# Rescheduling of the attention loop: output projection split into two halves, second-norm transposes deferred by one batch, and softmax exponentials, evacuations and residue copies reordered on the scalar and vector engines

A Trainium2 kernel in raw Bass, reviewed for correctness before it was run.

## The reference

~~~python
import numpy as np
import jax
import jax.numpy as jnp
def _softmax(x, axis=-1):
    return jax.nn.softmax(x, axis=axis)
def _gelu(x):
    return jax.nn.gelu(x, approximate=True)
def _silu(x):
    return jax.nn.silu(x)
def _sigmoid(x):
    return jax.nn.sigmoid(x)
def _layernorm(x, axis=-1, eps=1e-05):
    m = jnp.mean(x, axis=axis, keepdims=True)
    v = jnp.var(x, axis=axis, keepdims=True)
    return (x - m) / jnp.sqrt(v + eps)
def _scatter_add(tgt, idx, src, axis=0):
    return tgt.at[idx].add(src)
def _segment_sum(src, seg, n):
    return jax.ops.segment_sum(src, seg, n)
kernel_name = 'mk_xattn_ffn_d1_seqx_r4_265f0b'
def setup_inputs(seed: int=0):
    np.random.seed(seed)
    _w = jnp.asarray
    def _rec_inputs():
        import jax
        import jax.numpy as jnp
        _rk = jax.random.key(seed)
        x = 7.22e-05 + 1 * jax.random.normal(jax.random.fold_in(_rk, 1), (8, 112, 512), jnp.float32)
        _lenS = 112 - jax.random.randint(jax.random.fold_in(_rk, 7), (8,), 0, max(1, 112 // 4) + 1, jnp.int32)
        _lenS2 = 375 - jax.random.randint(jax.random.fold_in(_rk, 8), (8,), 0, max(1, 375 // 4) + 1, jnp.int32)
        _ctx_512P = jax.random.normal(jax.random.fold_in(_rk, 11), (8, 16, 128), jnp.float32)
        _ctx_512c = jax.random.dirichlet(jax.random.fold_in(_rk, 511), 0.3 * jnp.ones((16,), jnp.float32), (8, 375))
        _ctx_512t = jnp.einsum('bsk,bkd->bsd', _ctx_512c, _ctx_512P)
        _ctx_512t = _ctx_512t * jax.lax.rsqrt(jnp.mean(jnp.square(_ctx_512t)) + 1e-12) * 0.953939
        ctx_512 = -0.000514642 + 1.00011 * (_ctx_512t + 0.3 * jax.random.normal(jax.random.fold_in(_rk, 611), (8, 375, 128), jnp.float32))
        return (x, ctx_512)
    x, ctx_512 = _rec_inputs()
    def _L0_xattn_setup():
        import jax, jax.numpy as jnp
        import numpy as np
        B, S, H, NH, L = (2, 512, 512, 16, 128)
        HD = H // NH
        key = jax.random.key(seed)
        k1, k2, k3, k4, k5 = jax.random.split(key, 5)
        scale = 0.02
        return {'q': jax.random.normal(k1, (B, S, H), dtype=jnp.float32), 'latent_kv': jax.random.normal(k2, (B, S, L), dtype=jnp.float32), 'Wq': jax.random.normal(k3, (H, H), dtype=jnp.float32) * scale, 'Wkv_expand': jax.random.normal(k4, (2 * H, L), dtype=jnp.float32) * scale, 'Wout': jax.random.normal(k5, (H, H), dtype=jnp.float32) * scale}
    _L0_xattn_all = _L0_xattn_setup()
    _L0_xattn_in = {k: v for k, v in _L0_xattn_all.items() if k in ('Wq', 'Wkv_expand', 'Wout')}
    del _L0_xattn_all
    def _L0_ffn_setup():
        import jax, jax.numpy as jnp
        import numpy as np
        TOP_K = 2
        key = jax.random.key(seed)
        ks = jax.random.split(key, 6)
        B, S, H, F, E = (1, 512, 512, 352, 8)
        Fs = 2 * F
        std = jnp.float32(0.02)
        return {'hidden_states': jax.random.normal(ks[0], (B, S, H), jnp.float32), 'gate_weight': jax.random.normal(ks[1], (E, H), jnp.float32) * std, 'gate_up_weights': jax.random.normal(ks[2], (E, 2 * F, H), jnp.float32) * std, 'down_weights': jax.random.normal(ks[3], (E, H, F), jnp.float32) * std, 'shared_gate_up': jax.random.normal(ks[4], (2 * Fs, H), jnp.float32) * std, 'shared_down': jax.random.normal(ks[5], (H, Fs), jnp.float32) * std}
    _L0_ffn_all = _L0_ffn_setup()
    _L0_ffn_in = {k: v for k, v in _L0_ffn_all.items() if k in ('gate_weight', 'gate_up_weights', 'down_weights', 'shared_gate_up', 'shared_down')}
    del _L0_ffn_all
    return {'x': x, 'ctx_512': ctx_512, 'L0_xattn_Wq': _L0_xattn_in['Wq'], 'L0_xattn_Wkv_expand': _L0_xattn_in['Wkv_expand'], 'L0_xattn_Wout': _L0_xattn_in['Wout'], 'L0_ffn_gate_weight': _L0_ffn_in['gate_weight'], 'L0_ffn_gate_up_weights': _L0_ffn_in['gate_up_weights'], 'L0_ffn_down_weights': _L0_ffn_in['down_weights'], 'L0_ffn_shared_gate_up': _L0_ffn_in['shared_gate_up'], 'L0_ffn_shared_down': _L0_ffn_in['shared_down']}
def reference(x, ctx_512, L0_xattn_Wq, L0_xattn_Wkv_expand, L0_xattn_Wout, L0_ffn_gate_weight, L0_ffn_gate_up_weights, L0_ffn_down_weights, L0_ffn_shared_gate_up, L0_ffn_shared_down):
    import jax
    import jax.numpy as jnp
    def _L0_xattn_ref(q, latent_kv, Wq, Wkv_expand, Wout):
        import jax, jax.numpy as jnp
        import numpy as np
        B, S, H, NH, L = (2, 512, 512, 16, 128)
        HD = H // NH
        b, sq, _ = q.shape
        sk = latent_kv.shape[1]
        qp = q @ Wq.T
        kv = latent_kv @ Wkv_expand.T
        k, v = jnp.split(kv, 2, axis=-1)
        qh = qp.reshape(b, sq, NH, HD).transpose(0, 2, 1, 3)
        kh = k.reshape(b, sk, NH, HD).transpose(0, 2, 1, 3)
        vh = v.reshape(b, sk, NH, HD).transpose(0, 2, 1, 3)
        inv_sqrt_d = 1.0 / jnp.sqrt(jnp.float32(HD))
        scores = jnp.einsum('bhqd,bhkd->bhqk', qh, kh) * inv_sqrt_d
        causal = jnp.tril(jnp.ones((sq, sk), dtype=bool))
        scores = jnp.where(causal, scores, jnp.finfo(scores.dtype).min)
        attn = jax.nn.softmax(scores, axis=-1)
        out = jnp.einsum('bhqk,bhkd->bhqd', attn, vh)
        out = out.transpose(0, 2, 1, 3).reshape(b, sq, H)
        return out @ Wout.T
    def _L0_ffn_ref(hidden_states, gate_weight, gate_up_weights, down_weights, shared_gate_up, shared_down):
        import jax, jax.numpy as jnp
        import numpy as np
        TOP_K = 2
        B, S, H = hidden_states.shape
        E, twoF, _ = gate_up_weights.shape
        F = twoF // 2
        T = B * S
        x = hidden_states.reshape(T, H)
        logits = x @ gate_weight.T
        scores = jax.nn.softmax(logits, axis=-1)
        topk_w, topk_idx = jax.lax.top_k(scores, TOP_K)
        combine = jnp.zeros((T, E), x.dtype).at[jnp.arange(T)[:, None], topk_idx].add(topk_w)
        gu = jnp.einsum('th,efh->tef', x, gate_up_weights)
        act = jax.nn.silu(gu[..., :F]) * gu[..., F:]
        y = jnp.einsum('tef,te,ehf->th', act, combine, down_weights)
        Fs = shared_gate_up.shape[0] // 2
        sgu = x @ shared_gate_up.T
        sact = jax.nn.silu(sgu[:, :Fs]) * sgu[:, Fs:]
        y = y + sact @ shared_down.T
        return y.reshape(B, S, H)
    x = x + _L0_xattn_ref(_layernorm(x, axis=-1), ctx_512, L0_xattn_Wq, L0_xattn_Wkv_expand, L0_xattn_Wout)
    x = x + _L0_ffn_ref(_layernorm(x, axis=-1), L0_ffn_gate_weight, L0_ffn_gate_up_weights, L0_ffn_down_weights, L0_ffn_shared_gate_up, L0_ffn_shared_down)
    return x
_drawn_inputs = setup_inputs
def setup_inputs(seed=0):
    import zlib
    import numpy as np
    out = dict(_drawn_inputs(seed))
    spreads = {}
    factors = {'L0_xattn_Wq': 8.0,
     'L0_ffn_gate_weight': 5.505,
     'L0_ffn_gate_up_weights': 4.622,
     'L0_ffn_down_weights': 4.645,
     'L0_ffn_shared_gate_up': 3.661,
     'L0_ffn_shared_down': 3.662}
    for name, (base, spread) in spreads.items():
        noise = np.random.default_rng([zlib.crc32(name.encode()), seed]).standard_normal(out[name].shape)
        drawn = base * np.exp(spread * noise) if base else spread * noise
        out[name] = jnp.asarray(drawn.astype(out[name].dtype))
    for name, factor in factors.items():
        out[name] = (out[name] * factor).astype(out[name].dtype)
    return out
~~~

## The kernel before

This version passed the check below.

~~~python
import numpy as np
import concourse.bass as bass
from concourse import mybir
from concourse.alu_op_type import AluOpType as ALU
ACT = mybir.ActivationFunctionType
F32 = mybir.dt.float32
U32 = mybir.dt.uint32
I32 = mybir.dt.int32
F32R = mybir.dt.float32r
AX = mybir.AxisListType
P = 128
LN_EPS = 1e-5
MASKED = -3.0e38
class SbufMap:
    def __init__(self, nc):
        self.nc = nc
        self.at = -(-nc.sbuf_base // 32) * 32
    def region(self, nbytes):
        start, self.at = self.at, self.at + -(-nbytes // 32) * 32
        assert self.at <= self.nc.sbuf_usable_end, self.at
        return start
    def tensor(self, name, shape, dtype=F32):
        return self.inside([self.region(4 * int(np.prod(shape[1:]))), None], name, shape, dtype)
    def inside(self, cursor, name, shape, dtype=F32):
        nbytes = -(-4 * int(np.prod(shape[1:])) // 32) * 32
        t = self.nc.alloc_sbuf_tensor_at(name, shape, dtype, offset=cursor[0])
        cursor[0] += nbytes
        assert cursor[1] is None or cursor[0] <= cursor[1], name
        return t
def build(nc, x, ctxT, wqT, wkvT, woT, gateT, guT, dnT, sguT, sdnT, out):
    NB, SQ, H = x.shape
    L = ctxT.shape[0]
    C = H // P
    HD = 32
    NH = H // HD
    R = P // HD
    E = guT.shape[0]
    F = dnT.shape[1]
    FS = sdnT.shape[0]
    T = NB * SQ
    TOPK = 2
    NT = (TOPK * T + E * (P - 1)) // P
    FK = [(k, min(P, F - k)) for k in range(0, F, P)]
    FSK = [(k, min(P, FS - k)) for k in range(0, FS, P)]
    NQ = 4
    TQ = T // NQ
    BQ = NB // NQ
    SCALE = float(np.float32(1.0) / np.sqrt(np.float32(HD)))
    assert L == P and NT == 21 and NB == 8 and R == 4 and TQ == BQ * SQ
    m = SbufMap(nc)
    GU, DN = C * 2 * F, len(FK) * H
    w_exp_at = m.region(4 * E * (GU + DN))
    w_gu = nc.alloc_sbuf_tensor_at("w_gu", [P, E * GU], F32, offset=w_exp_at)
    w_dn = nc.alloc_sbuf_tensor_at("w_dn", [P, E * DN], F32, offset=w_exp_at + 4 * E * GU)
    w_shared_at = m.region(4 * (C * 2 * FS + len(FSK) * H))
    shared = [w_shared_at, m.at]
    w_sgu = m.inside(shared, "w_sgu", [P, C, 2 * FS])
    att2 = list(shared)
    w_sdn = m.inside(shared, "w_sdn", [P, len(FSK), H])
    xres = m.tensor("xres", [SQ, NB, H])
    x2nT_at = m.region(4 * C * T)
    x2nT = nc.alloc_sbuf_tensor_at("x2nT", [P, C, T], F32, offset=x2nT_at)
    ident = m.tensor("ident", [P, P])
    w_gate = m.tensor("w_gate", [P, C, E])
    small = [m.at, nc.sbuf_usable_end]
    BLK = 4
    NBLK = NB // BLK
    W = BLK * SQ
    att = [w_exp_at, w_shared_at]
    def loaded_and_split(name, shape):
        at = att[0]
        raw = m.inside(att, name, shape)
        lo = nc.alloc_sbuf_tensor_at(name + "_lo", shape, F32R, offset=at)
        return raw, (m.inside(att, name + "_hi", shape, F32R), lo)
    w_q, w_q2 = loaded_and_split("w_q", [P, C, H])
    w_kv, w_kv2 = loaded_and_split("w_kv", [P, 2 * H])
    w_o, w_o2 = loaded_and_split("w_o", [P, C, H])
    ctx, ctx2 = loaded_and_split("ctx", [P, NB, SQ])
    mask = m.inside(att, "mask", [SQ, C, SQ])
    xn = [m.inside(att, f"xn{i}", [SQ, H]) for i in range(2)]
    xnT = (m.inside(att, "xnT_hi", [P, C, W], F32R), m.inside(att, "xnT_lo", [P, C, W], F32R))
    qT = [m.inside(att, f"qT{i}", [P, C, W]) for i in range(NBLK)]
    kT = [m.inside(att, f"kT{i}", [P, C, W]) for i in range(NBLK)]
    v_sb = m.inside(att, "v_sb", [SQ, H])
    score = [m.inside(att2, f"score{r}", [SQ, C, SQ]) for r in range(R)]
    prob = [m.inside(att, f"prob{r}", [SQ, C, SQ]) for r in range(R)]
    probT = [m.inside(att, f"probT{r}", [SQ, C, SQ]) for r in range(R)]
    oT = (m.inside(att2, "oT_hi", [P, C, SQ], F32R), m.inside(att2, "oT_lo", [P, C, SQ], F32R))
    keep = [att[0], w_shared_at]
    keep_from = keep[0]
    x2n = m.inside(keep, "x2n", [SQ, H])
    x2n_all = m.inside(keep, "x2n_all", [SQ, NB, H])
    loop = [x2nT_at, x2nT_at + 4 * C * T]
    xsT = m.inside(loop, "xsT", [P, C, P])
    silu_e = m.inside(loop, "silu_e", [P, F])
    act_e = m.inside(loop, "act_e", [P, F])
    actT_e = m.inside(loop, "actT_e", [P, len(FK), P])
    y_sb = m.inside(loop, "y_sb", [P, H])
    gath = [w_shared_at, m.at]
    y_tok = m.inside(gath, "y_tok", [SQ, NB, TOPK, H])
    sb = lambda name, shape, dtype=F32: m.inside(small, name, shape, dtype)
    silu_s = [sb(f"silu_s{i}", [P, TQ]) for i in range(2)]
    actT_s = sb("actT_s", [P, len(FSK), TQ])
    xs_in = sb("xs_in", [P, H])
    zeros = xs_in
    negmax = sb("negmax", [SQ, R, C])
    rowsum = sb("rowsum", [SQ, R, C])
    rrow = sb("rrow", [SQ, R, C])
    bn1, mv1, var1, rstd1 = (sb(n, [SQ, NB, k]) for n, k in (("bn1", 6), ("mv1", 2), ("var1", 1), ("rstd1", 1)))
    bn2, mv2, var2, rstd2 = (sb(n, [SQ, NB, k]) for n, k in (("bn2", 6), ("mv2", 2), ("var2", 1), ("rstd2", 1)))
    minus_half = sb("minus_half", [SQ, 1])
    sb = lambda name, shape, dtype=F32: m.inside(keep, name, shape, dtype)
    tri = sb("tri", [SQ, SQ])
    ones = sb("ones", [SQ, P])
    down8 = sb("down8", [SQ, NB, E])
    below = sb("below", [P, E, E])
    thresh = sb("thresh", [P, E, T // P])
    tile_no = sb("tile_no", [1, NT, E])
    rt = lambda name: sb(name, [SQ, NB, E])
    logit, pexp, prb, eq, cand, oh1, oh2, prb2 = (rt(n) for n in "logit pexp prb eq cand oh1 oh2 prb2".split())
    rv = lambda name: sb(name, [SQ, NB])
    lmax, lsum, lrec, first1, first2 = (rv(n) for n in "lmax lsum lrec first1 first2".split())
    topw = m.inside(small, "topw", [SQ, TOPK, NB])
    picked = sb("picked", [SQ, NB + 1, E])
    before = sb("before", [SQ, NB + 1, E])
    count = sb("count", [P, E])
    overs = sb("over", [P, E, T // P])
    tiles = sb("tiles", [P, E])
    tilesb = sb("tilesb", [P, E, E])
    base = sb("base", [P, E])
    slot = rt("slot")
    slot1 = rt("slot1")
    slot2 = rt("slot2")
    slot_i = m.inside(small, "slot_i", [SQ, TOPK, NB], U32)
    started = sb("started", [1, NT, E])
    eid_f = sb("eid_f", [1, NT])
    eid = m.inside(small, "eid", [1, NT], I32)
    bank = [nc.alloc_psum_tensor(f"bank{i}", [P, 512], F32) for i in range(8)]
    S = bank[0:4]
    A, B, CC, D = bank[4:8]
    xs_dram = nc.dram_tensor("xs_dram", [NT * P, H], F32, kind="Internal")
    ys_dram = nc.dram_tensor("ys_dram", [NT * P, H], F32, kind="Internal")
    names = (
        "x0 xrest wq wkv wo wgate ctx sgu sdnw we "
        "const zt sel zero "
        "ctx_hi ctx_lo wkv_hi wkv_lo wq_hi wq_lo wo_hi wo_lo "
        "bs1 st1 rs1a rs1b xn T1 xnT_hi xnT_lo Q QT K KT V Vs "
        "S ms mask exp rr prob PT probT O oT_hi oT_lo "
        "op x1 bs2 st2 rs2a rs2b x2n cp T2 x2T "
        "lg rt rtc lexp trip rank pos scat "
        "sg ssil sact sdn sres "
        "xin Tx xsT eg esil eact Ta aT edn ey yst fin out").split()
    s = {n: nc.alloc_semaphore(f"s_{n}") for n in names}
    s_gat = [nc.alloc_semaphore(f"s_gat{b}") for b in range(NB)]
    def chunked(b, n=H):
        return b[0:SQ, 0:n]
    def wait_alone(eng, sem, value):
        eng.wait_ge(sem, value)
        eng.nop(nofuse=True)
    with nc.Block() as block:
        @block.sync
        def _(sp):
            sp.dma_start(ctx[:, :, :], ctxT[:, :, 0:SQ]).then_inc(s["ctx"], 16)
            sp.dma_start(xres[:, 0, :], x[0]).then_inc(s["x0"], 16)
            sp.dma_start(w_kv[:, :], wkvT).then_inc(s["wkv"], 16)
            sp.dma_start(xres[:, 1:NB, :], x[1:NB].rearrange("b q d -> q b d")).then_inc(s["xrest"], 16)
            sp.dma_start(w_q[:, :, :], wqT.rearrange("(c p) d -> p c d", p=P)).then_inc(s["wq"], 16)
            sp.dma_start(w_o[:, :, :], woT.rearrange("(c p) d -> p c d", p=P)).then_inc(s["wo"], 16)
            sp.dma_start(w_gate[:, :, :], gateT).then_inc(s["wgate"], 16)
            sp.wait_ge(s["zt"], 1)
            sp.dma_start(xs_dram[:, :].rearrange("(n p) d -> p n d", p=P),
                         zeros[:, :].unsqueeze(1).to_broadcast([P, NT, H])).then_inc(s["zero"], 16)
            sp.dma_start(w_sgu[:, :, :], sguT).then_inc(s["sgu"], 16)
            def load_gu(e, sem):
                sp.dma_start(w_gu[:, e * GU:(e + 1) * GU], guT[e].rearrange("p c f -> p (c f)")).then_inc(sem, 16)
            def load_dn(e, sem):
                k2 = F // P * P
                at = w_dn[:, e * DN:(e + 1) * DN].rearrange("p (k d) -> p k d", d=H)
                sp.dma_start(at[:, 0:k2 // P, :],
                             dnT[e, 0:k2, :].rearrange("(k p) d -> p k d", p=P)).then_inc(sem, 16)
                sp.dma_start(at[0:F - k2, k2 // P, :], dnT[e, k2:F, :]).then_inc(sem, 16)
            n_early = sum(w_exp_at + 4 * (E * GU + (e + 1) * DN) <= keep_from for e in range(E))
            sp.wait_ge(s["op"], NB)
            whole = FS // P * P
            sp.dma_start(w_sdn[:, 0:whole // P, :],
                         sdnT[0:whole, :].rearrange("(k p) d -> p k d", p=P)).then_inc(s["sdnw"], 16)
            sp.dma_start(w_sdn[0:FS - whole, whole // P, :], sdnT[whole:FS, :]).then_inc(s["sdnw"], 16)
            for e in range(E):
                load_gu(e, s["we"])
            for e in range(n_early):
                load_dn(e, s["we"])
            sp.wait_ge(s["pos"], 3)
            sp.wait_ge(s["scat"], 16 * TOPK * NB)
            for e in range(n_early, E):
                load_dn(e, s["we"])
            def load_x(i):
                sp.dma_start(xs_in[:, :], xs_dram[bass.ds(i * P, P), :]).then_inc(s["xin"], 16)
            def store_y(i):
                sp.dma_start(ys_dram[bass.ds(i * P, P), :], y_sb[:, :]).then_inc(s["yst"], 16)
            load_x(0)
            sp.wait_ge(s["Tx"], 1)
            load_x(1)
            with sp.Fori(1, NT - 1) as i:
                sp.wait_ge(s["Tx"], i + 1)
                load_x(i + 1)
                sp.wait_ge(s["ey"], i)
                store_y(i - 1)
            for i in (NT - 2, NT - 1):
                sp.wait_ge(s["ey"], i + 1)
                store_y(i)
            for b in range(NB):
                sp.wait_ge(s["fin"], b + 1)
                sp.dma_start(out[b], xres[:, b, :]).then_inc(s["out"], 16)
            sp.wait_ge(s["out"], 16 * NB)
        @block.gpsimd
        def _(pool):
            cnt = [0]
            def own(ins):
                cnt[0] += 1
                ins.then_inc(s["sel"], 1)
                pool.wait_ge(s["sel"], cnt[0])
            own(pool.memset(ident[:, :], 0.0))
            pool.affine_select(out=ident[:, :], in_=ident[:, :], compare_op=ALU.not_equal, fill=1.0, base=0,
                               pattern=[[-1, P]], channel_multiplier=1).then_inc(s["const"], 1)
            pool.memset(minus_half[:, :], -0.5).then_inc(s["const"], 1)
            pool.memset(zeros[:, :], 0.0).then_inc(s["zt"], 1)
            own(pool.memset(mask[:, :, :], 0.0))
            pool.affine_select(out=mask[:, :, :], in_=mask[:, :, :], compare_op=ALU.is_ge, fill=MASKED, base=0,
                               pattern=[[0, C], [-1, SQ]], channel_multiplier=1).then_inc(s["const"], 1)
            pool.wait_ge(s["const"], 3)
            def rstd(n, stats, var, rs, mv, own_sem, done):
                pool.wait_ge(s[stats], n + 1)
                pool.tensor_scalar(var[:, n, :], mv[:, n, 1:2], LN_EPS, 1.0, ALU.add, ALU.mult).then_inc(s[own_sem], 1)
                pool.wait_ge(s[own_sem], n + 1)
                pool.tensor_tensor(rs[:, n, :], var[:, n, :], minus_half[:, :], ALU.pow).then_inc(s[done], 1)
            for n in range(NB):
                rstd(n, "st1", var1, rstd1, mv1, "rs1a", "rs1b")
            pool.wait_ge(s["wo"], 16)
            pool.tensor_copy(w_o2[0][:, :, :], w_o[:, :, :]).then_inc(s["wo_hi"], 1)
            pool.wait_ge(s["wo_hi"], 1)
            pool.tensor_tensor(w_o2[1][:, :, :], w_o[:, :, :], w_o2[0][:, :, :].bitcast(F32), ALU.subtract)\
                .then_inc(s["wo_lo"], 1)
            own(pool.memset(tri[:, :], 1.0))
            own(pool.affine_select(out=tri[:, :], in_=tri[:, :], compare_op=ALU.is_gt, fill=0.0, base=0,
                                   pattern=[[1, SQ]], channel_multiplier=-1))
            own(pool.memset(ones[:, :], 1.0))
            own(pool.iota(down8[:, :, :], [[0, NB], [-1, E]], base=E, channel_multiplier=0,
                          allow_small_or_imprecise_dtypes=True))
            own(pool.memset(below[:, :, :], 1.0))
            own(pool.affine_select(out=below[:, :, :], in_=below[:, :, :], compare_op=ALU.is_gt, fill=0.0, base=0,
                                   pattern=[[1, E], [-1, E]], channel_multiplier=0))
            own(pool.iota(thresh[:, :, :], [[0, E], [P, T // P]], base=0, channel_multiplier=0,
                          allow_small_or_imprecise_dtypes=True))
            own(pool.iota(tile_no[:, :, :], [[1, NT], [0, E]], base=0, channel_multiplier=0,
                          allow_small_or_imprecise_dtypes=True))
            pool.memset(before[:, 0:1, :], 0.0).then_inc(s["const"], 1)
            for n in range(NB):
                rstd(n, "st2", var2, rstd2, mv2, "rs2a", "rs2b")
                pool.wait_ge(s["x2n"], n + 1)
                pool.tensor_copy(x2n_all[:, n, :], x2n[:, :]).then_inc(s["cp"], 1)
            pool.wait_ge(s["zero"], 16)
            pool.wait_ge(s["cp"], NB)
            pool.wait_ge(s["pos"], 2)
            for b in range(NB):
                for k in range(TOPK):
                    pool.indirect_dma_start(
                        out=xs_dram[:, :], out_offset=bass.IndirectOffsetOnAxis(ap=slot_i[:, k, b:b + 1], axis=0),
                        in_=x2n_all[:, b, :], in_offset=None).then_inc(s["scat"], 16)
            pool.wait_ge(s["yst"], 16 * NT)
            for b in range(NB):
                for k in range(TOPK):
                    pool.indirect_dma_start(
                        out=y_tok[:, b, k, :], out_offset=None, in_=ys_dram[:, :],
                        in_offset=bass.IndirectOffsetOnAxis(ap=slot_i[:, k, b:b + 1], axis=0)).then_inc(s_gat[b], 16)
        @block.tensor
        def _(pe):
            def transposes(dst, src):
                for c in range(C):
                    ins = pe.transpose(dst[:, c * SQ:(c + 1) * SQ], src[:, c * P:(c + 1) * P], ident[0:SQ, 0:SQ])
                return ins
            def product(dst, terms):
                passes = [(a[i], b[j]) for a, b in terms for i, j in ((1, 0), (0, 1), (0, 0))]
                for n, (a, b) in enumerate(passes):
                    ins = pe.matmul(dst, a, b, start=n == 0, stop=n == len(passes) - 1)
                return ins
            def both(pair, *at):
                return tuple(t[at] for t in pair)
            every = slice(None)
            def t1(n, bank_):
                pe.wait_ge(s["xn"], n + 1)
                transposes(bank_, xn[n % 2]).then_inc(s["T1"], 1)
            def q_proj(k, j, bank_):
                product(bank_[:, 0:W], [(both(w_q2, every, c, slice(j * P, (j + 1) * P)), both(xnT, every, c, every))
                                        for c in range(C)]).then_inc(s["Q"], 1)
            def k_proj(k, j, bank_):
                product(bank_[:, 0:W], [(both(w_kv2, every, slice(j * P, (j + 1) * P)),
                                         both(ctx2, every, slice(k * BLK, (k + 1) * BLK), every))]).then_inc(s["K"], 1)
            def v_proj(n):
                product(A[0:SQ, :], [(both(ctx2, every, n, every), both(w_kv2, every, slice(H, 2 * H)))])\
                    .then_inc(s["V"], 1)
            def out_proj(n):
                pe.wait_ge(s["oT_hi"], n + 1)
                pe.wait_ge(s["oT_lo"], n + 1)
                product(D[0:SQ, :], [(both(oT, every, c, every), both(w_o2, every, c, every)) for c in range(C)])\
                    .then_inc(s["op"], 1)
            def t2(n):
                pe.wait_ge(s["x2n"], n + 1)
                transposes(B, x2n).then_inc(s["T2"], 1)
            def scores(b):
                k, cols = b // BLK, slice(b % BLK * SQ, (b % BLK + 1) * SQ)
                pe.wait_ge(s["QT"], C * (k + 1))
                pe.wait_ge(s["KT"], C * (k + 1))
                for c in range(C):
                    for r in range(R):
                        rows = slice(HD * r, HD * (r + 1))
                        ins = pe.matmul(S[r][0:SQ, c * SQ:(c + 1) * SQ], qT[k][rows, c, cols], kT[k][rows, c, cols],
                                        start=True, stop=True)
                        if c == C - 1:
                            ins.then_inc(s["S"], 1)
            pe.wait_ge(s["const"], 3)
            for what in ("ctx_hi", "ctx_lo", "wkv_hi", "wkv_lo"):
                pe.wait_ge(s[what], 1)
            for j in range(C):
                k_proj(0, j, bank[4 + j])
            for n in range(BLK):
                t1(n, S[n])
            for what, value in (("wq_hi", 1), ("wq_lo", 1), ("xnT_hi", BLK), ("xnT_lo", BLK)):
                pe.wait_ge(s[what], value)
            for j in range(C):
                pe.wait_ge(s["KT"], j + 1)
                q_proj(0, j, bank[4 + j])
            scores(0)
            for n in range(BLK, NB):
                pe.wait_ge(s["QT"], n - BLK + 1)
                t1(n, bank[n])
            pe.wait_ge(s["xnT_hi"], BLK + 1)
            pe.wait_ge(s["xnT_lo"], BLK + 1)
            v_proj(0)
            pe.wait_ge(s["xnT_hi"], NB)
            pe.wait_ge(s["xnT_lo"], NB)
            def fill(j):
                q_proj(1, j, D)
                k_proj(1, j, CC)
            fill(0)
            for b in range(NB):
                if b + 1 < NB:
                    pe.wait_ge(s["mask"], R * (b + 1))
                    scores(b + 1)
                if 1 <= b + 1 < C:
                    pe.wait_ge(s["QT"], C + b + 1)
                    if b >= 2:
                        pe.wait_ge(s["x1"], b - 1)
                    pe.wait_ge(s["KT"], C + b + 1)
                    if b >= 1:
                        pe.wait_ge(s["oT_hi"], b)
                        pe.wait_ge(s["oT_lo"], b)
                    fill(b + 1)
                for r in range(R):
                    pe.wait_ge(s["prob"], R * b + r + 1)
                    if r == 0:
                        pe.wait_ge(s["Vs"], b + 1)
                    if r == 1 and b >= 2:
                        pe.wait_ge(s["x2T"], b - 1)
                    if r >= 2:
                        pe.wait_ge(s["probT"], R * b + r - 1)
                    for c in range(C):
                        ins = pe.transpose((A, B)[r % 2][0:SQ, c * SQ:(c + 1) * SQ], prob[r][:, c, :],
                                           ident[0:SQ, 0:SQ])
                    ins.then_inc(s["PT"], 1)
                if b >= 1:
                    pe.wait_ge(s["QT"], C * NBLK if b >= C - 1 else C + b + 1)
                    if b >= 2:
                        pe.wait_ge(s["x1"], b - 1)
                    if b == 1:
                        pe.wait_ge(s["wo_hi"], 1)
                        pe.wait_ge(s["wo_lo"], 1)
                    out_proj(b - 1)
                pe.wait_ge(s["KT"], C * NBLK if b >= C - 1 else C + b + 2)
                for h in range(NH):
                    r, c = h % R, h // R
                    if c == 0:
                        pe.wait_ge(s["probT"], R * b + r + 1)
                    ins = pe.matmul(CC[HD * r:HD * (r + 1), c * SQ:(c + 1) * SQ], v_sb[:, h * HD:(h + 1) * HD],
                                    probT[r][:, c, :], start=True, stop=True)
                ins.then_inc(s["O"], 1)
                if b + 1 < NB:
                    v_proj(b + 1)
                if b >= 1:
                    t2(b - 1)
            pe.wait_ge(s["x1"], NB - 1)
            out_proj(NB - 1)
            def shared_block(q):
                for j, (k, w) in enumerate(FSK):
                    n = len(FSK) * q + j
                    G, U = S[j % 2], S[2 + j % 2]
                    if j >= 2:
                        wait_alone(pe, s["sact"], n - 1)
                    for dst, f0 in ((G, k), (U, FS + k)):
                        for c in range(C):
                            ins = pe.matmul(dst[0:w, 0:TQ], w_sgu[:, c, f0:f0 + w], x2nT[:, c, bass.ds(q * TQ, TQ)],
                                            start=c == 0, stop=c == C - 1)
                    ins.then_inc(s["sg"], 1)
                pe.wait_ge(s["sdnw"], 32)
                for t in range(BQ):
                    dst = (A, D)[t]
                    for j, (k, w) in enumerate(FSK):
                        if t == 0:
                            pe.wait_ge(s["sact"], len(FSK) * q + j + 1)
                        ins = pe.matmul(dst[0:SQ, :], actT_s[0:w, j, t * SQ:(t + 1) * SQ], w_sdn[0:w, j, :],
                                        start=j == 0, stop=j == len(FSK) - 1)
                    ins.then_inc(s["sdn"], 1)
            pe.wait_ge(s["sgu"], 16)
            pe.wait_ge(s["mask"], R * NB)
            pe.wait_ge(s["x2T"], NB - 1)
            pe.wait_ge(s["x1"], NB)
            t2(NB - 1)
            shared_block(0)
            pe.wait_ge(s["x2T"], NB)
            pe.wait_ge(s["wgate"], 16)
            for b in range(NB):
                for c in range(C):
                    ins = pe.matmul(B[0:SQ, b * E:(b + 1) * E], x2nT[:, c, b * SQ:(b + 1) * SQ], w_gate[:, c, :],
                                    start=c == 0, stop=c == C - 1)
            ins.then_inc(s["lg"], 1)
            pe.wait_ge(s["sres"], BQ)
            shared_block(1)
            pe.wait_ge(s["trip"], 1)
            pe.matmul(B[0:SQ, 0:NB * E], tri[:, :], picked[:, 0:NB, :], start=True, stop=False)
            pe.matmul(B[0:SQ, 0:NB * E], ones[:, 0:SQ], before[:, 0:NB, :], start=False, stop=True).then_inc(s["rank"], 1)
            pe.matmul(CC[:, 0:E], ones[:, :], before[:, NB, :], start=True, stop=True).then_inc(s["rank"], 1)
            with pe.Fori(2, NQ) as q:
                pe.wait_ge(s["sres"], BQ * q)
                shared_block(q)
            def gate_up(i):
                pe.wait_ge(s["xsT"], i + 1)
                e = pe.value_load(eid[0:1, bass.ds(i, 1)], min_val=0, max_val=E - 1)
                for dst, f0 in ((S[0], 0), (S[1], F)):
                    for c in range(C):
                        ins = pe.matmul(dst[:, 0:F], xsT[:, c, :], w_gu[:, bass.ds(e * GU + (c * 2 * F + f0), F)],
                                        start=c == 0, stop=c == C - 1)
                    ins.then_inc(s["eg"], 1)
            def t_x(i):
                pe.wait_ge(s["xin"], 16 * i + 16)
                for c in range(C):
                    ins = pe.transpose(S[2][:, c * P:(c + 1) * P], xs_in[:, c * P:(c + 1) * P], ident[:, :])
                ins.then_inc(s["Tx"], 1)
            def down(i):
                pe.wait_ge(s["aT"], i + 1)
                e = pe.value_load(eid[0:1, bass.ds(i, 1)], min_val=0, max_val=E - 1)
                for j, (k, w) in enumerate(FK):
                    ins = pe.matmul(A[:, :], actT_e[0:w, j, :], w_dn[0:w, bass.ds(e * DN + j * H, H)],
                                    start=j == 0, stop=j == len(FK) - 1)
                ins.then_inc(s["edn"], 1)
            def t_act(i):
                pe.wait_ge(s["eact"], i + 1)
                for j, (k, w) in enumerate(FK):
                    ins = pe.transpose(S[3][0:w, j * P:(j + 1) * P], act_e[:, k:k + w], ident[:, :])
                ins.then_inc(s["Ta"], 1)
            pe.wait_ge(s["sres"], NB)
            t_x(0)
            pe.wait_ge(s["pos"], 3)
            pe.wait_ge(s["we"], 16 * 3 * E)
            gate_up(0)
            t_x(1)
            t_act(0)
            gate_up(1)
            t_x(2)
            down(0)
            t_act(1)
            with pe.Fori(2, NT - 1) as i:
                gate_up(i)
                t_x(i + 1)
                pe.wait_ge(s["ey"], i - 1)
                down(i - 1)
                t_act(i)
            gate_up(NT - 1)
            pe.wait_ge(s["ey"], NT - 2)
            down(NT - 2)
            t_act(NT - 1)
            pe.wait_ge(s["ey"], NT - 1)
            down(NT - 1)
        @block.scalar
        def _(act):
            def copy_out(dst, src, sem):
                act.activation(dst, src, ACT.Copy).then_inc(s[sem], 1)
            def as_chunks(b, w=SQ, p=P):
                return b[0:p, 0:C * w].rearrange("p (c q) -> p c q", c=C)
            def hi(dst, src, sem):
                copy_out(dst, src, sem)
            def put_xnT(n, bank_):
                act.wait_ge(s["T1"], n + 1)
                at = n % BLK * SQ
                hi(xnT[0][:, :, at:at + SQ], as_chunks(bank_), "xnT_hi")
            def put_qT(k, j, bank_):
                act.wait_ge(s["Q"], C * k + j + 1)
                copy_out(qT[k][:, j, :], bank_[:, 0:W], "QT")
            def put_kT(k, j, bank_):
                act.wait_ge(s["K"], C * k + j + 1)
                copy_out(kT[k][:, j, :], bank_[:, 0:W], "KT")
            def put_v(n):
                act.wait_ge(s["V"], n + 1)
                copy_out(v_sb[:, :], A[0:SQ, :], "Vs")
            def put_x2T(n):
                act.wait_ge(s["T2"], n + 1)
                copy_out(x2nT[:, :, n * SQ:(n + 1) * SQ], as_chunks(B), "x2T")
            def exps(b, r):
                act.wait_ge(s["mask"], R * b + r + 1)
                if b >= 1:
                    act.wait_ge(s["PT"], R * (b - 1) + r + 1)
                for c in range(C):
                    ins = act.activation(prob[r][:, c, :], score[r][:, c, :], ACT.Exp, bias=negmax[:, r, c:c + 1],
                                         accum_out=rowsum[:, r, c:c + 1])
                ins.then_inc(s["exp"], 1)
            def put_pT(b, r):
                act.wait_ge(s["PT"], R * b + r + 1)
                copy_out(probT[r][:, :, :], as_chunks((A, B)[r % 2], p=SQ), "probT")
            act.wait_ge(s["ctx"], 16)
            hi(ctx2[0][:, :, :], ctx[:, :, :], "ctx_hi")
            act.wait_ge(s["wkv"], 16)
            hi(w_kv2[0][:, :], w_kv[:, :], "wkv_hi")
            for j in range(C):
                put_kT(0, j, bank[4 + j])
            act.wait_ge(s["wq"], 16)
            hi(w_q2[0][:, :, :], w_q[:, :, :], "wq_hi")
            for n in range(BLK):
                put_xnT(n, S[n])
            for j in range(C):
                put_qT(0, j, bank[4 + j])
            for n in range(BLK, NB):
                put_xnT(n, bank[n])
                exps(0, n - BLK)
            put_v(0)
            put_qT(1, 0, D)
            put_kT(1, 0, CC)
            for b in range(NB):
                if 1 <= b + 1 < C:
                    put_qT(1, b + 1, D)
                    put_kT(1, b + 1, CC)
                for r in range(R):
                    put_pT(b, r)
                    if b + 1 < NB:
                        exps(b + 1, r)
                act.wait_ge(s["O"], b + 1)
                hi(oT[0][:, :, :], as_chunks(CC), "oT_hi")
                if b + 1 < NB:
                    put_v(b + 1)
                if b >= 1:
                    put_x2T(b - 1)
            def shared_silu(q):
                for j, (k, w) in enumerate(FSK):
                    act.wait_ge(s["sg"], len(FSK) * q + j + 1)
                    act.activation(silu_s[j % 2][0:w, :], S[j % 2][0:w, 0:TQ], ACT.Silu).then_inc(s["ssil"], 1)
            put_x2T(NB - 1)
            shared_silu(0)
            act.wait_ge(s["rt"], 1)
            act.activation(pexp[:, :, :], logit[:, :, :], ACT.Exp).then_inc(s["lexp"], 1)
            shared_silu(1)
            with act.Fori(2, NQ) as q:
                shared_silu(q)
            def put_xsT(i):
                act.wait_ge(s["Tx"], i + 1)
                copy_out(xsT[:, :, :], as_chunks(S[2], w=P), "xsT")
            def silu(i):
                act.wait_ge(s["eg"], 2 * i + 1)
                act.activation(silu_e[:, :], S[0][:, 0:F], ACT.Silu).then_inc(s["esil"], 1)
            def put_y(i, wait=True):
                act.wait_ge(s["edn"], i + 1)
                if wait:
                    act.wait_ge(s["yst"], 16 * i)
                copy_out(y_sb[:, :], A[:, :], "ey")
            act.wait_ge(s["sdn"], NB)
            put_xsT(0)
            silu(0)
            put_xsT(1)
            silu(1)
            put_xsT(2)
            put_y(0, wait=False)
            with act.Fori(2, NT - 1) as i:
                silu(i)
                put_xsT(i + 1)
                put_y(i - 1)
            silu(NT - 1)
            put_y(NT - 2)
            put_y(NT - 1)
        @block.vector
        def _(dve):
            def stats(n, bn, mv, own_sem, done):
                dve.bn_stats(bn[:, n, :], xres[:, n, :]).then_inc(s[own_sem], 1)
                dve.wait_ge(s[own_sem], n + 1)
                dve.bn_aggr(mv[:, n, :], bn[:, n, :]).then_inc(s[done], 1)
            def apply(n, dst, mv, rs, ready, done):
                dve.wait_ge(s[ready], n + 1)
                dve.tensor_scalar(dst[:, :], xres[:, n, :], mv[:, n, 0:1], rs[:, n, :],
                                  ALU.subtract, ALU.mult).then_inc(s[done], 1)
            def lo(parts, src, hi_sem, value, sem, at):
                dve.wait_ge(s[hi_sem], value)
                hi_, lo_ = (t[at] for t in parts)
                dve.tensor_tensor(lo_, src, hi_.bitcast(F32), ALU.subtract).then_inc(s[sem], 1)
            def as_chunks(b):
                return b[:, 0:C * SQ].rearrange("p (c q) -> p c q", c=C)
            def stats1(n):
                stats(n, bn1, mv1, "bs1", "st1")
            def apply1(n):
                if n >= 2:
                    dve.wait_ge(s["T1"], n - 1)
                apply(n, xn[n % 2], mv1, rstd1, "rs1b", "xn")
            def xnT_lo(n, bank_):
                at = n % BLK * SQ
                lo(xnT, as_chunks(bank_), "xnT_hi", n + 1, "xnT_lo", (slice(None), slice(None), slice(at, at + SQ)))
            def add_attention(n):
                dve.wait_ge(s["op"], n + 1)
                dve.tensor_tensor(xres[:, n, :], xres[:, n, :], D[0:SQ, :], ALU.add).then_inc(s["x1"], 1)
                dve.wait_ge(s["x1"], n + 1)
                stats(n, bn2, mv2, "bs2", "st2")
            def apply2(n):
                if n >= 1:
                    dve.wait_ge(s["cp"], n)
                    dve.wait_ge(s["T2"], n)
                apply(n, x2n, mv2, rstd2, "rs2b", "x2n")
            def masked(b, r):
                dve.wait_ge(s["S"], R * b + r + 1)
                dve.scalar_tensor_tensor(out=score[r][:, :, :].rearrange("p c k -> p (c k)"),
                                         in0=S[r][0:SQ, 0:C * SQ], scalar=SCALE,
                                         in1=mask[:, :, :].rearrange("p c k -> p (c k)"),
                                         op0=ALU.mult, op1=ALU.add).then_inc(s["ms"], 1)
                dve.wait_ge(s["ms"], R * b + r + 1)
                dve.tensor_reduce(negmax[:, r, :], score[r][:, :, :], AX.X, ALU.max, negate=True)\
                   .then_inc(s["mask"], 1)
            def normalised(b, r):
                dve.wait_ge(s["exp"], R * b + r + 1)
                dve.reciprocal(rrow[:, r, :], rowsum[:, r, :]).then_inc(s["rr"], 1)
                dve.wait_ge(s["rr"], R * b + r + 1)
                dve.tensor_tensor(prob[r][:, :, :], prob[r][:, :, :],
                                  rrow[:, r, :].unsqueeze(2).to_broadcast([SQ, C, SQ]), ALU.mult)\
                   .then_inc(s["prob"], 1)
            whole = slice(None)
            dve.wait_ge(s["x0"], 16)
            stats1(0)
            dve.wait_ge(s["ctx"], 16)
            lo(ctx2, ctx[:, :, :], "ctx_hi", 1, "ctx_lo", (whole, whole, whole))
            apply1(0)
            dve.wait_ge(s["wkv"], 16)
            lo(w_kv2, w_kv[:, :], "wkv_hi", 1, "wkv_lo", (whole, whole))
            dve.wait_ge(s["xrest"], 16)
            stats1(1)
            stats1(2)
            apply1(1)
            stats1(3)
            apply1(2)
            xnT_lo(0, S[0])
            apply1(3)
            xnT_lo(1, S[1])
            dve.wait_ge(s["wq"], 16)
            lo(w_q2, w_q[:, :, :], "wq_hi", 1, "wq_lo", (whole, whole, whole))
            xnT_lo(2, S[2])
            xnT_lo(3, S[3])
            for n in range(BLK, NB):
                stats1(n)
            apply1(BLK)
            apply1(BLK + 1)
            dve.wait_ge(s["const"], 3)
            masked(0, 0)
            masked(0, 1)
            xnT_lo(BLK, bank[BLK])
            apply1(BLK + 2)
            masked(0, 2)
            xnT_lo(BLK + 1, bank[BLK + 1])
            apply1(BLK + 3)
            masked(0, 3)
            for n in range(BLK + 2, NB):
                xnT_lo(n, bank[n])
            for r in range(R):
                normalised(0, r)
            for b in range(NB):
                if b + 1 < NB:
                    for r in range(R):
                        masked(b + 1, r)
                if b >= 1:
                    add_attention(b - 1)
                if b + 1 < NB:
                    normalised(b + 1, 0)
                    normalised(b + 1, 1)
                if b >= 1:
                    apply2(b - 1)
                if b + 1 < NB:
                    normalised(b + 1, 2)
                lo(oT, as_chunks(CC), "oT_hi", b + 1, "oT_lo", (whole, whole, whole))
                if b + 1 < NB:
                    normalised(b + 1, 3)
            add_attention(NB - 1)
            apply2(NB - 1)
            def shared_act(q):
                for j, (k, w) in enumerate(FSK):
                    dve.wait_ge(s["ssil"], len(FSK) * q + j + 1)
                    dve.tensor_tensor(actT_s[0:w, j, :], S[2 + j % 2][0:w, 0:TQ], silu_s[j % 2][0:w, :], ALU.mult)\
                       .then_inc(s["sact"], 1)
                for t in range(BQ):
                    dve.wait_ge(s["sdn"], BQ * q + t + 1)
                    at = xres[:, bass.ds(q * BQ + t, 1), :].rearrange("q b d -> q (b d)")
                    dve.tensor_tensor(at, at, (A, D)[t][0:SQ, :], ALU.add).then_inc(s["sres"], 1)
            cnt = [0]
            def link(ins):
                cnt[0] += 1
                ins.then_inc(s["rtc"], 1)
                dve.wait_ge(s["rtc"], cnt[0])
            def over_e(v):
                return v.unsqueeze(2).to_broadcast([SQ, NB, E])
            def pick(p, top, first, oh):
                link(dve.tensor_reduce(top, p[:, :, :], AX.X, ALU.max))
                link(dve.tensor_tensor(eq[:, :, :], p[:, :, :], over_e(top), ALU.is_equal))
                link(dve.tensor_tensor(cand[:, :, :], eq[:, :, :], down8[:, :, :], ALU.mult))
                link(dve.tensor_reduce(first[:, :], cand[:, :, :], AX.X, ALU.max))
                link(dve.tensor_tensor(oh[:, :, :], down8[:, :, :], over_e(first[:, :]), ALU.is_equal))
            shared_act(0)
            dve.wait_ge(s["lg"], 1)
            dve.wait_ge(s["const"], 4)
            lg = B[0:SQ, 0:NB * E].rearrange("p (b e) -> p b e", e=E)
            link(dve.tensor_reduce(lmax[:, :], lg, AX.X, ALU.max))
            dve.tensor_tensor(logit[:, :, :], lg, over_e(lmax[:, :]), ALU.subtract).then_inc(s["rt"], 1)
            dve.wait_ge(s["lexp"], 1)
            link(dve.tensor_reduce(lsum[:, :], pexp[:, :, :], AX.X, ALU.add))
            link(dve.reciprocal(lrec[:, :], lsum[:, :]))
            link(dve.tensor_tensor(prb[:, :, :], pexp[:, :, :], over_e(lrec[:, :]), ALU.mult))
            pick(prb, topw[:, 0, :], first1, oh1)
            link(dve.scalar_tensor_tensor(out=prb2[:, :, :], in0=oh1[:, :, :], scalar=-2.0, in1=prb[:, :, :],
                                          op0=ALU.mult, op1=ALU.add))
            pick(prb2, topw[:, 1, :], first2, oh2)
            link(dve.tensor_tensor(picked[:, 0:NB, :], oh1[:, :, :], oh2[:, :, :], ALU.add))
            for b in range(NB):
                last = dve.tensor_tensor(before[:, b + 1, :], before[:, b, :], picked[:, b, :], ALU.add)
                if b < NB - 1:
                    link(last)
            last.then_inc(s["trip"], 1)
            shared_act(1)
            dve.wait_ge(s["rank"], 2)
            link(dve.tensor_copy(count[:, :], CC[:, 0:E]))
            link(dve.tensor_tensor(overs[:, :, :], count[:, :].unsqueeze(2).to_broadcast([P, E, T // P]),
                                   thresh[:, :, :], ALU.is_gt))
            link(dve.tensor_reduce(tiles[:, :], overs[:, :, :], AX.X, ALU.add))
            link(dve.tensor_tensor(tilesb[:, :, :], tiles[:, :].unsqueeze(1).to_broadcast([P, E, E]),
                                   below[:, :, :], ALU.mult))
            link(dve.tensor_reduce(base[:, :], tilesb[:, :, :], AX.X, ALU.add))
            link(dve.scalar_tensor_tensor(out=slot[:, :, :], in0=base[0:SQ, :].unsqueeze(1).to_broadcast([SQ, NB, E]),
                                          scalar=float(P), in1=B[0:SQ, 0:NB * E].rearrange("p (b e) -> p b e", e=E),
                                          op0=ALU.mult, op1=ALU.add))
            link(dve.tensor_tensor(slot1[:, :, :], slot[:, :, :], oh1[:, :, :], ALU.mult))
            link(dve.tensor_tensor(slot2[:, :, :], slot[:, :, :], oh2[:, :, :], ALU.mult))
            with nc.allow_low_precision(reason="slots are whole numbers under 2^24, exact in both types"):
                dve.tensor_reduce(slot_i[:, 0, :], slot1[:, :, :], AX.X, ALU.add).then_inc(s["pos"], 1)
                dve.tensor_reduce(slot_i[:, 1, :], slot2[:, :, :], AX.X, ALU.add).then_inc(s["pos"], 1)
            link(dve.tensor_tensor(started[:, :, :], tile_no[:, :, :], base[0:1, :].unsqueeze(1).to_broadcast([1, NT, E]),
                                   ALU.is_ge))
            link(dve.tensor_reduce(eid_f[:, :], started[:, :, :], AX.X, ALU.add))
            dve.tensor_scalar(eid[:, :], eid_f[:, :], -1.0, None, ALU.add).then_inc(s["pos"], 1)
            with dve.Fori(2, NQ) as q:
                shared_act(q)
            def expert_act(i):
                dve.wait_ge(s["esil"], i + 1)
                dve.wait_ge(s["eg"], 2 * i + 2)
                dve.tensor_tensor(act_e[:, :], S[1][:, 0:F], silu_e[:, :], ALU.mult).then_inc(s["eact"], 1)
                dve.wait_ge(s["Ta"], i + 1)
                whole, rest = F // P, F % P
                dve.tensor_copy(actT_e[:, 0:whole, :], S[3][:, 0:whole * P].rearrange("p (k t) -> p k t", k=whole))
                dve.tensor_copy(actT_e[0:rest, whole, :], S[3][0:rest, whole * P:(whole + 1) * P]).then_inc(s["aT"], 1)
            expert_act(0)
            with dve.Fori(1, NT) as i:
                expert_act(i)
            for b in range(NB):
                dve.wait_ge(s_gat[b], 16 * TOPK)
                link(dve.scalar_tensor_tensor(out=xres[:, b, :], in0=y_tok[:, b, 0, :], scalar=topw[:, 0, b:b + 1],
                                              in1=xres[:, b, :], op0=ALU.mult, op1=ALU.add))
                dve.scalar_tensor_tensor(out=xres[:, b, :], in0=y_tok[:, b, 1, :], scalar=topw[:, 1, b:b + 1],
                                         in1=xres[:, b, :], op0=ALU.mult, op1=ALU.add).then_inc(s["fin"], 1)
def kernel(x, ctx_512, L0_xattn_Wq, L0_xattn_Wkv_expand, L0_xattn_Wout, L0_ffn_gate_weight,
           L0_ffn_gate_up_weights, L0_ffn_down_weights, L0_ffn_shared_gate_up, L0_ffn_shared_down):
    import concourse.bacc as bacc
    from concourse.bass_utils import run_bass_kernel_spmd
    def by_rows(w):
        t = np.swapaxes(np.asarray(w), -1, -2)
        t = t.reshape(*t.shape[:-2], t.shape[-2] // P, P, t.shape[-1])
        return np.swapaxes(t, -3, -2)
    arrays = {
        "x": x,
        "ctxT": np.asarray(ctx_512).transpose(2, 0, 1),
        "wqT": np.asarray(L0_xattn_Wq).T,
        "wkvT": np.asarray(L0_xattn_Wkv_expand).T,
        "woT": np.asarray(L0_xattn_Wout).T,
        "gateT": by_rows(L0_ffn_gate_weight),
        "guT": by_rows(L0_ffn_gate_up_weights),
        "dnT": np.swapaxes(np.asarray(L0_ffn_down_weights), 1, 2),
        "sguT": by_rows(L0_ffn_shared_gate_up),
        "sdnT": np.asarray(L0_ffn_shared_down).T,
    }
    arrays = {n: np.ascontiguousarray(a) for n, a in arrays.items()}
    nc = bacc.Bacc("TRN2", target_bir_lowering=False, num_devices=1, dynamic_dma_scratch_size=8192)
    args = [nc.dram_tensor(n, a.shape, F32, kind="ExternalInput").ap() for n, a in arrays.items()]
    out = nc.dram_tensor("out", x.shape, F32, kind="ExternalOutput").ap()
    build(nc, *args, out)
    result = run_bass_kernel_spmd(nc, [arrays], core_ids=[0])
    return result.results[0]["out"]
~~~

## The change

The change aims to keep the tensor engine busy during the per-batch attention loop. The output projection of the previous batch is split into two accumulation halves, placed between the probability transposes, so that matmuls fill the time in which the scalar engine evacuates banks `A` and `B`. The transposes of the second layernorm move to the start of a later trip. The scalar and vector engines are reordered to match: two `put_pT` copies are paired, two of the exponentials run after `put_v`, and the low part of `oT` is produced before `apply2`.

~~~diff
--- before.py
+++ after.py
@@ -277,12 +277,12 @@
             def transposes(dst, src):
                 for c in range(C):
                     ins = pe.transpose(dst[:, c * SQ:(c + 1) * SQ], src[:, c * P:(c + 1) * P], ident[0:SQ, 0:SQ])
                 return ins
-            def product(dst, terms):
+            def product(dst, terms, start=True, stop=True):
                 passes = [(a[i], b[j]) for a, b in terms for i, j in ((1, 0), (0, 1), (0, 0))]
                 for n, (a, b) in enumerate(passes):
-                    ins = pe.matmul(dst, a, b, start=n == 0, stop=n == len(passes) - 1)
+                    ins = pe.matmul(dst, a, b, start=start and n == 0, stop=stop and n == len(passes) - 1)
                 return ins
             def both(pair, *at):
                 return tuple(t[at] for t in pair)
             every = slice(None)
@@ -297,13 +297,15 @@
                                          both(ctx2, every, slice(k * BLK, (k + 1) * BLK), every))]).then_inc(s["K"], 1)
             def v_proj(n):
                 product(A[0:SQ, :], [(both(ctx2, every, n, every), both(w_kv2, every, slice(H, 2 * H)))])\
                     .then_inc(s["V"], 1)
-            def out_proj(n):
+            def out_proj(n, first, last):
                 pe.wait_ge(s["oT_hi"], n + 1)
                 pe.wait_ge(s["oT_lo"], n + 1)
-                product(D[0:SQ, :], [(both(oT, every, c, every), both(w_o2, every, c, every)) for c in range(C)])\
-                    .then_inc(s["op"], 1)
+                ins = product(D[0:SQ, :], [(both(oT, every, c, every), both(w_o2, every, c, every))
+                                           for c in range(first, last)], first == 0, last == C)
+                if last == C:
+                    ins.then_inc(s["op"], 1)
             def t2(n):
                 pe.wait_ge(s["x2n"], n + 1)
                 transposes(B, x2n).then_inc(s["T2"], 1)
             def scores(b):
@@ -342,8 +344,10 @@
                 q_proj(1, j, D)
                 k_proj(1, j, CC)
             fill(0)
             for b in range(NB):
+                if b >= 2:
+                    t2(b - 2)
                 if b + 1 < NB:
                     pe.wait_ge(s["mask"], R * (b + 1))
                     scores(b + 1)
                 if 1 <= b + 1 < C:
@@ -366,16 +370,18 @@
                     for c in range(C):
                         ins = pe.transpose((A, B)[r % 2][0:SQ, c * SQ:(c + 1) * SQ], prob[r][:, c, :],
                                            ident[0:SQ, 0:SQ])
                     ins.then_inc(s["PT"], 1)
-                if b >= 1:
-                    pe.wait_ge(s["QT"], C * NBLK if b >= C - 1 else C + b + 1)
-                    if b >= 2:
-                        pe.wait_ge(s["x1"], b - 1)
-                    if b == 1:
-                        pe.wait_ge(s["wo_hi"], 1)
-                        pe.wait_ge(s["wo_lo"], 1)
-                    out_proj(b - 1)
+                    if b >= 1 and r == 1:
+                        pe.wait_ge(s["QT"], C * NBLK if b >= C - 1 else C + b + 2)
+                        if b >= 2:
+                            pe.wait_ge(s["x1"], b - 1)
+                        if b == 1:
+                            pe.wait_ge(s["wo_hi"], 1)
+                            pe.wait_ge(s["wo_lo"], 1)
+                        out_proj(b - 1, 0, C // 2)
+                    if b >= 1 and r == 3:
+                        out_proj(b - 1, C // 2, C)
                 pe.wait_ge(s["KT"], C * NBLK if b >= C - 1 else C + b + 2)
                 for h in range(NH):
                     r, c = h % R, h // R
                     if c == 0:
@@ -384,12 +390,11 @@
                                     probT[r][:, c, :], start=True, stop=True)
                 ins.then_inc(s["O"], 1)
                 if b + 1 < NB:
                     v_proj(b + 1)
-                if b >= 1:
-                    t2(b - 1)
+            t2(NB - 2)
             pe.wait_ge(s["x1"], NB - 1)
-            out_proj(NB - 1)
+            out_proj(NB - 1, 0, C)
             def shared_block(q):
                 for j, (k, w) in enumerate(FSK):
                     n = len(FSK) * q + j
                     G, U = S[j % 2], S[2 + j % 2]
@@ -535,22 +540,26 @@
             for b in range(NB):
                 if 1 <= b + 1 < C:
                     put_qT(1, b + 1, D)
                     put_kT(1, b + 1, CC)
-                for r in range(R):
+                if b >= 2:
+                    put_x2T(b - 2)
+                for r in range(0, R, 2):
                     put_pT(b, r)
+                    put_pT(b, r + 1)
                     if b + 1 < NB:
-                        exps(b + 1, r)
+                        exps(b + 1, r // 2)
                 act.wait_ge(s["O"], b + 1)
                 hi(oT[0][:, :, :], as_chunks(CC), "oT_hi")
                 if b + 1 < NB:
                     put_v(b + 1)
-                if b >= 1:
-                    put_x2T(b - 1)
+                    exps(b + 1, 2)
+                    exps(b + 1, 3)
             def shared_silu(q):
                 for j, (k, w) in enumerate(FSK):
                     act.wait_ge(s["sg"], len(FSK) * q + j + 1)
                     act.activation(silu_s[j % 2][0:w, :], S[j % 2][0:w, 0:TQ], ACT.Silu).then_inc(s["ssil"], 1)
+            put_x2T(NB - 2)
             put_x2T(NB - 1)
             shared_silu(0)
             act.wait_ge(s["rt"], 1)
             act.activation(pexp[:, :, :], logit[:, :, :], ACT.Exp).then_inc(s["lexp"], 1)
@@ -679,14 +688,13 @@
                     add_attention(b - 1)
                 if b + 1 < NB:
                     normalised(b + 1, 0)
                     normalised(b + 1, 1)
+                lo(oT, as_chunks(CC), "oT_hi", b + 1, "oT_lo", (whole, whole, whole))
                 if b >= 1:
                     apply2(b - 1)
                 if b + 1 < NB:
                     normalised(b + 1, 2)
-                lo(oT, as_chunks(CC), "oT_hi", b + 1, "oT_lo", (whole, whole, whole))
-                if b + 1 < NB:
                     normalised(b + 1, 3)
             add_attention(NB - 1)
             apply2(NB - 1)
             def shared_act(q):
~~~

## The check

The check is the build for the chip, then a run in the instruction-level simulator with its race detector on. The run must end, and the outputs must be finite and agree with the reference within bounds. The ways it can end:

A. it passes
B. a data race: two accesses to the same memory (SBUF, PSUM or DRAM) that nothing orders, a PSUM bank conflict among them
C. a semaphore race: a wait that different increments can meet, or an increment or clear that is not ordered with a wait and can change what the wait sees
D. deadlock or hang: instructions wait on each other for ever, whether the build finds the cycle, the simulator stops, or the run times out
E. NaN or inf turns up in an output or on the way
F. wrong values: finite, but they differ from the reference by more than the check allows
G. a read of memory that was never written or still holds another tile's data, or an access out of bounds
H. the build refuses the kernel: no space, an operand or instruction that the hardware rules do not allow, or a check of the builder such as low-precision accumulation
I. the chip stops the program with an error

## The review, before the run

**Split group in bank `D` (most changed).** `out_proj(b - 1, 0, C // 2)` opens the group with `start` on its first pass only. `out_proj(b - 1, C // 2, C)` continues without `start` and closes with `stop`. Between them PE only transposes into `A` (r=2) and `B` (r=3). By the Trainium skill's PSUM page, `first_mm` clears bits only in its own bank, so `D` keeps its bits and partial sum. `op` rises only when `last == C`, so `add_attention` cannot read a half sum. The accumulation order is unchanged, and so are the numbers.

**Earlier writers and readers of `D`.** The first half now runs before the `probT` waits of r=2 and r=3, which used to cover `put_qT(1, b + 1, D)` indirectly. The QT wait was raised to `C + b + 2` to match. After `fill(2)` at b=1 the needed count is 7 and the wait is 7; at b=2 it is 8 and 8; from b=3 it is 8. The read by `add_attention(b-2)` is covered by `x1 >= b-1`. `fill(3)` at b=2 waits `x1 >= 1`.

**`oT` reuse.** The second half reads `oT` later than the first. The next `oT_hi` write waits `O >= b+1`, and PE issues that increment after the second half. `oT_lo` follows `oT_hi`. This is safe.

**Bank `B`.** `t2(b-2)` at the start of trip b overwrites r=3 of trip b-1. PE already waited `probT >= R*(b-1)+4` in the head loop. The r=1 transpose waits `x2T >= b-1`, which is exactly `put_x2T(b-2)`. After the loop, `t2(6)` follows `probT >= 32`, and `t2(7)` follows `x2T >= 7`.

**Banks `A` and `CC`.**
- `A` is guarded by `Vs` at r=0, by `probT` at r=2, and by the head-loop waits before `v_proj`.
- `CC` is rewritten only after `oT_hi` and `oT_lo` reach b, through `fill` or `out_proj`, and after the KT wait.

**SBUF reuse.**
- `exps(b+1, r)` still waits for `PT` of (b, r) before overwriting `prob[r]` and `rowsum`.
- `score[r]` and `negmax` are rewritten by `masked(b+1, r)` in vector trip b. All four `normalised(b, r)` calls, each with its `exp` wait, ran in trip b-1.
- `exps` still runs in order 0, 1, 2, 3, so the counts `R*b+r+1` keep their meaning.
- `probT` and `v_sb` are rewritten after `O`.
- `x2n` is protected by `cp` and `T2` in `apply2`.
- The weight loads over the attention region still wait `op >= 8`, which follows the last reads.

**Deadlock.**
- The vector engine now blocks on `lo(oT, b)` before `apply2(b-1)`. That needs `O(b)`. Before `O(b)`, PE needs `x2n >= b-1`, meaning `apply2(b-2)` from vector trip b-1, and never `apply2(b-1)`. The deferral of `t2` makes this legal.
- `normalised(b+1, 0)` and `normalised(b+1, 1)` precede `lo`. Their exponentials precede the scalar engine's `O` wait and need only `masked(b+1, ·)`, which opens vector trip b.
- `exps(b+1, 2)` and `exps(b+1, 3)` come after `put_v`, and `normalised(b+1, 2)` and `normalised(b+1, 3)` come after `lo`.
- `apply2(b-1)` needs `T2 >= b-1`, satisfied by `t2(b-2)` at the start of PE trip b.
- Tail: PE `t2(6)` needs `apply2(6)` from vector trip 7. The scalar engine then runs `put_x2T(6)` and `put_x2T(7)`. `apply2(7)` needs `T2 >= 7`. This closes without a cycle.

**Counts.** `T2`, `x2T`, `op`, `exp` and `probT` end at 8, 8, 8, 32 and 32, as before. Each semaphore keeps a single incrementing engine.

**Build.** No new shape, dtype, allocation or operand appears.

The place deserving the least trust is the open accumulation group in `D` across the transposes, together with its raised QT count. Both hold up.

A 93%, B 2.5%, C 0.5%, D 2%, E 0.3%, F 1%, G 0.3%, H 0.3%, I 0.1%

Forecast: A

## The result

The version passed the check.

## An earlier try

An earlier version of this change failed with a data race:

~~~text
PsumBankConflict: PSUM bank conflict (core 0): Activation READ(bank7) and the earlier PE WRITE(bank7) both use PSUM bank 7, partitions 0-31, and nothing orders them: the earlier instruction is PE instruction #237 and engine Activation is only synchronized with PE instructions through #220. Two engines may not access one 2048-byte PSUM bank within the same 32-partition quadrant at the same time, reads included and whether or not their bytes overlap (here partitions 0-111 on PE and 0-127 on Activation): the bank is one single-ported RAM per partition and the hardware does not arbitrate. On trn2 the NEFF runs to completion and NRT reports TRAINIUM_NC_ERROR_TYPE_PSUM_COLLISION (NRT_EXEC_COMPLETED_WITH_ERR, code 1004), a colliding read can return corrupted data and a colliding Activation or DVE write is mostly dropped; measured for every pairing of a PE write, an Activation read or write and a DVE read or write in one block, clean across quadrants and across banks. Order the two with a semaphore wait, or put them on different banks. (neuron-cc's scheduler fences such pairs, in a pass concourse does not run; Tile serializes the accesses to each PSUM bank.)
[cut]
~~~

From that version to this one:

~~~diff
--- before.py
+++ after.py
@@ -372,7 +372,7 @@
                                            ident[0:SQ, 0:SQ])
                     ins.then_inc(s["PT"], 1)
                     if b >= 1 and r == 1:
-                        pe.wait_ge(s["QT"], C * NBLK if b >= C - 1 else C + b + 1)
+                        pe.wait_ge(s["QT"], C * NBLK if b >= C - 1 else C + b + 2)
                         if b >= 2:
                             pe.wait_ge(s["x1"], b - 1)
                         if b == 1:
~~~

## Why

The earlier try decides the riskiest place. Its only difference from this version is the constant in one wait before the first half of the output projection. That version had a PSUM bank conflict on `bank7`, and this one passes.

**Bank `D` and the QT count.** `A, B, CC, D = bank[4:8]`, so `bank7` is `D`. The report gives 112 partitions on PE and 128 on Activation. A 112-partition PE write to `D` in the attention loop is `product(D[0:SQ, :], ...)` in `out_proj`. The 128-partition read is `copy_out(qT[k][:, j, :], bank_[:, 0:W], "QT")`, reached from `put_qT(1, b + 1, D)`.

The numbers agree when matmuls and transposes alone are counted from 1:

- 12 (`k_proj`), 16 (`t1`), 48 (`q_proj`), 16 (`scores(0)`), 16 (`t1`), 3 (`v_proj(0)`) and 15 (`fill(0)`) make 126.
- Trip b=0 adds 16 + 15 + 16 + 16 + 3, which makes 192.
- In trip b=1, `scores(2)` ends at 208 and the q part of `fill(2)` at 220, the last instruction Activation is synchronized with.
- The k part ends at 223, the r=0 and r=1 transposes at 231, and the six passes of the first half at 237, the reported write.

`QT` reaches 4 after block 0, and `put_qT(1, j, D)` raises it to 5 + j. At b=1 the last fill of `D` is j=2, so 7 is needed. The earlier try waited for C + b + 1 = 6, which only proves j=1 was read. At b=2 it waited for 7 where 8 is needed. This version waits for `C + b + 2`, giving 7 and 8, and `C * NBLK` = 8 from b=3.

The kernel before had the same smaller count and passed. There `out_proj` came after the whole `r` loop, so PE had already passed `pe.wait_ge(s["probT"], R * b + r - 1)` at r=2. That count is raised by `put_pT(b, 0)`, which follows `put_qT(1, b + 1, D)` on the scalar engine. Moving the first half ahead of that wait removed the cover.

**The open sum in `D`.** The second half passes `first == 0` as false, so no `start` on `D` occurs between the halves, and the r=2 and r=3 transposes go to `A` and `B`. The Trainium skill's PSUM page says a matmul that begins a group clears the accumulate bits of its whole bank in the quadrants it writes. On a chip, a `start` on the second half would therefore have dropped the first two chunks and left finite wrong values (not run). `if last == C:` keeps `op` from rising on a half sum.

**Bank `B`.** `t2(b - 2)` opens trip b after the head loop of trip b-1 has waited for all four `probT` copies. The r=1 transposes then wait `pe.wait_ge(s["x2T"], b - 1)`, exactly the count `put_x2T(b - 2)` gives.

**Progress.** On the vector engine `lo(oT, ...)` now precedes `apply2(b - 1)`. It waits for `oT_hi` at b + 1, hence for `O` of the same trip. PE's `t2(b - 2)` needs only `apply2(b - 2)`, from vector trip b-1. Had `t2(b - 1)` stood at the head of trip b, PE would wait there for `x2n` = b. The vector engine raises that after `lo`, which needs the `O` that PE issues later in the same trip, so the two would form a cycle (not run).

**Not settled.** Only the QT constant was varied. The guards on `A`, `B`, `CC`, `oT` and `prob` rest on reading the code and on the one pass. No timing is shown, so the intended overlap is unproven.

## On a chip

The pass as shown gives no time, so whether the split fills idle tensor-engine time on a chip is open; nothing shown settles it. The Trainium skill's "ScalarE: Activation LUTs" page says exponentials come from piecewise cubics with measurable error. Nothing shown says whether the simulator computes them the same way.

## The review in hindsight

The forecast was right, and the deciding step is the one on earlier writers and readers of `D`. The review noticed that the first half "now runs before the `probT` waits of r=2 and r=3, which used to cover `put_qT(1, b + 1, D)` indirectly". It then worked the counts: "at b=1 the needed count is 7 and the wait is 7; at b=2 it is 8 and 8". The earlier try failed on exactly this, with 6 and 7 in those places.

It also named the open group in `D`, with its raised QT count, as the place deserving the least trust. That matches where the failed run broke. Its deadlock argument traced the new order of `lo` and `apply2` against the deferred `t2`, down to the tail, and holds up against the code. Two remarks in it are looser than the code. The deferral is needed for a `t2` at the head of the trip; at its old place, after the `O` increment, the new order of `lo` and `apply2` would not have needed it (by reading, not run). And the exponentials before the `O` wait need not only `masked(b+1, ·)`: `exps` also waits on `PT`, a count the preceding `put_pT` has already waited for.

## What to carry to other kernels

When an instruction moves earlier on an engine, list the waits it used to come after and ask which buffers they protected without naming them. Here a wait on `probT` had been covering a read of bank `D`, and a QT count that was too small did no harm until the move. Recompute the explicit count from the last fill of that bank, trip by trip. When a matmul group is split in two, check that only the first pass carries `start`, that no other group starts in the same bank and quadrants between the halves, and that the completion count rises only after the last pass.
